# Sandwich-norm transformer block: rotary attention and a top-1 routed expert feed-forward

A Trainium2 kernel in raw Bass, and a series of changes to it. Each change is traced through the code, then its result is given.

The kernel normalises `x`, runs rotary self-attention over 64 (batch, head pair) steps, adds the normalised result to `x`, and routes each token to one of 8 experts. Five engine queues run side by side and are ordered only by the semaphores written in the code. Attention alternates two buffers by `r`, and the `ffn` buffers take over the SBUF space of the `attn` buffers after `s_free`. Tokens are scattered by expert into 39 slots of 128 rows, and a slot loop of 13 passes of three slots carries them from load through transpose, first matmul, Relu and second matmul to the store in `z_sorted`. A gather then brings the rows back for the gated sum, the last layer norm and the residual.

## The inputs

The reference program's inputs, by name, type and shape:

~~~text
L0_attn_x: float32 [8, 512, 128]
L0_attn_ln_gamma: float32 [128]
L0_attn_ln_beta: float32 [128]
L0_attn_w_qkv: float32 [128, 3072]
L0_attn_w_out: float32 [1024, 128]
L0_ffn_centroids: float32 [8, 128]
L0_ffn_ln_g: float32 [8, 128]
L0_ffn_ln_b: float32 [8, 128]
L0_ffn_w1: float32 [8, 512, 128]
L0_ffn_b1: float32 [8, 512]
L0_ffn_w2: float32 [8, 128, 512]
L0_ffn_b2: float32 [8, 128]
~~~

## The kernel

This version passes the check below.

~~~python
from contextlib import ExitStack
import numpy as np
import concourse.bass as bass
from concourse import mybir
F32 = mybir.dt.float32
F32R = mybir.dt.float32r
I32 = mybir.dt.int32
U32 = mybir.dt.uint32
ALU = mybir.AluOpType
ACT = mybir.ActivationFunctionType
AX = mybir.AxisListType
B, N, D = 8, 512, 128
H, DH = 16, 64
E, F = 8, 512
P = 128
EPS = 1e-5
SCALE = DH ** -0.5
NP = H // 2
PAIRS = B * NP
KT = N // P
TILES = B * KT
HALF = DH // 2
WC = 4 * P
SLOTS = TILES + E - 1
FC = F // P
def sandwich_program(nc, x, wqk, wv, wo, rope, gb, cent_t, eg, eb, w1t, b1, w2t, b2, out):
    xs_sorted = nc.dram_tensor("xs_sorted", (SLOTS * P, D), F32, kind="Internal").ap()
    xt_whole = nc.dram_tensor("xt_whole", (B, P, N), F32, kind="Internal").ap()
    z_sorted = nc.dram_tensor("z_sorted", (SLOTS * P, D), F32, kind="Internal").ap()
    ctx = ExitStack()
    with ctx:
        def sem(name):
            return ctx.enter_context(nc.semaphore(name))
        def keep(name, shape, dt=F32):
            return ctx.enter_context(nc.sbuf_tensor(name, shape, dt))
        acc = keep("acc", [P, TILES, D])
        ident = keep("ident", [P, P])
        ones = keep("ones", [P, P])
        gbs = keep("gbs", [P, 2])
        small = keep("small", [P, 6, TILES])
        minus_half = keep("minus_half", [P, TILES])
        attn = ExitStack()
        def at(name, shape, dt=F32):
            return attn.enter_context(nc.sbuf_tensor(name, shape, dt))
        probs = at("probs", [P, 2, 2, KT, N])
        xt_hi = at("xt_hi", [P, B * N], F32R)
        xt_lo = at("xt_lo", [P, B * N], F32R)
        wqk_all = at("wqk_all", [P, NP, 2 * WC], F32R)
        wqk_st = at("wqk_st", [P, 2, 2 * WC], F32R)
        wv_st = at("wv_st", [P, 2, 2 * DH])
        wo_st = at("wo_st", [P, 2, D])
        xt_st = at("xt_st", [P, 2, N])
        kk = at("kk", [P, 2, 2, 2, N], F32R)
        qq = at("qq", [P, 2, 2, 2, N], F32R)
        vals = at("vals", [P, 2, KT, 2 * DH])
        psums = at("psums", [P, 2, 2, N])
        rope_c = at("rope_c", [P, 2, N])
        rope_s = at("rope_s", [P, 2, N])
        roped = at("roped", [P, 2, N])
        cs = at("cs", [P, 3, N])
        mxp = at("mxp", [P, P])
        rden = at("rden", [P, N])
        onorm = at("onorm", [P, N])
        xin = probs[:, 0].rearrange("p h k n -> p (h k n)").rearrange("p (t d) -> p t d", d=D)
        xsq = probs[:, 1].rearrange("p h k n -> p (h k n)").rearrange("p (t d) -> p t d", d=D)
        xt = probs[:, 1].rearrange("p h k n -> p (h k n)")
        w_land = psums[:, :].rearrange("p r h n -> p (r h) n")
        LAND = 4
        attn.close()
        ffn = ExitStack()
        def ff(name, shape, dt=F32):
            return ffn.enter_context(nc.sbuf_tensor(name, shape, dt))
        x1 = ff("x1", [P, TILES, D])
        xs = ff("xs", [P, TILES, D])
        xh = ff("xh", [P, TILES, D])
        tmp = ff("tmp", [P, TILES, D])
        w1s = ff("w1s", [P, E, F])
        w2s = ff("w2s", [P, E, FC, D])
        b1s = ff("b1s", [P, E, F])
        b2s = ff("b2s", [P, E, D])
        egb = ff("egb", [P, 2, E])
        cts = ff("cts", [P, E])
        upper = ff("upper", [P, P])
        iota8 = ff("iota8", [P, E])
        iota128 = ff("iota128", [P, TILES])
        iotas = ff("iotas", [P, SLOTS])
        aff = ff("aff", [P, TILES, E])
        oh = ff("oh", [P, TILES, E])
        ra = ff("ra", [P, TILES, E])
        rb = ff("rb", [P, TILES, E])
        tot = ff("tot", [P, TILES, E])
        cmp = ff("cmp", [P, E, TILES])
        ex = ff("ex", [P, 6, E])
        tcmp = ff("tcmp", [P, SLOTS, E])
        texp = ff("texp", [P, SLOTS])
        texp_i = ff("texp_i", [P, SLOTS], I32)
        rt = ff("rt", [P, 6, TILES])
        pos = ff("pos", [P, TILES], U32)
        zeros = ff("zeros", [P, D])
        row_in = ff("row_in", [P, 3, D])
        xte = ff("xte", [P, 3, P])
        hrow = ff("hrow", [P, 3, F])
        hcol = ff("hcol", [P, 3, FC, P])
        zrow = ff("zrow", [P, 3, D])
        ffn.close()
        bank = [ctx.enter_context(nc.psum_tensor(f"bank{i}", [P, 512], F32)) for i in range(4)]
        st_ps = ctx.enter_context(nc.psum_tensor("st_ps", [P, 2, N], F32))
        mx_ps = ctx.enter_context(nc.psum_tensor("mx_ps", [P, 2, N], F32))
        scr0, scr1, o_ps, aux_ps = bank
        z_ps = [mx_ps[:, 0, 0:D], mx_ps[:, 1, 0:D], st_ps[:, 0, 0:D]]
        s_x = sem("s_x")
        s_const = sem("s_const")
        s_w = [sem(f"s_w{i}") for i in range(4)]
        s_gconst = sem("s_gconst")
        s_vc = sem("s_vc")
        s_pc = sem("s_pc")
        s_sq = sem("s_sq")
        s_sqin = sem("s_sqin")
        s_var = sem("s_var")
        s_rstd = sem("s_rstd")
        s_norm = sem("s_norm")
        s_tr = sem("s_tr")
        s_xt = sem("s_xt")
        s_xhi = sem("s_xhi")
        s_xlo = sem("s_xlo")
        s_xtw = sem("s_xtw")
        s_whi = sem("s_whi")
        s_wlo = sem("s_wlo")
        s_wdma = sem("s_wdma")
        stage_in = [sem("stage_in0"), sem("stage_in1")]
        wo_in = [sem("wo_in0"), sem("wo_in1")]
        pe_proj = sem("pe_proj")
        rope_read = sem("rope_read")
        rope_added = sem("rope_added")
        hi_done = sem("hi_done")
        lo_done = sem("lo_done")
        v_read = sem("v_read")
        max_mm = sem("max_mm")
        max_read = sem("max_read")
        t_done = sem("t_done")
        mask_done = sem("mask_done")
        st_mm = sem("st_mm")
        exp_done = sem("exp_done")
        av_done = sem("av_done")
        pool_sum = sem("pool_sum")
        den_mm = sem("den_mm")
        den_read = sem("den_read")
        o_read = sem("o_read")
        out_mm = sem("out_mm")
        out_read = sem("out_read")
        s_free = sem("s_free")
        s_fw = sem("s_fw")
        s_fx = sem("s_fx")
        s_zero = sem("s_zero")
        s_xsT = sem("s_xsT")
        s_xsTc = sem("s_xsTc")
        s_aff = sem("s_aff")
        s_mx = sem("s_mx")
        s_ea = sem("s_ea")
        s_oh = sem("s_oh")
        s_rank = sem("s_rank")
        s_route = sem("s_route")
        s_scat = sem("s_scat")
        fin = [sem(f"fin{i}") for i in range(3)]
        ft = [sem(f"ft{i}") for i in range(3)]
        fxt = [sem(f"fxt{i}") for i in range(3)]
        fh = [sem(f"fh{i}") for i in range(3)]
        fhb = [sem(f"fhb{i}") for i in range(3)]
        fht = [sem(f"fht{i}") for i in range(3)]
        fhr = [sem(f"fhr{i}") for i in range(3)]
        fz = [sem(f"fz{i}") for i in range(3)]
        fzb = [sem(f"fzb{i}") for i in range(3)]
        fout = [sem(f"fout{i}") for i in range(3)]
        s_gath = sem("s_gath")
        s_res = sem("s_res")
        s_out = sem("s_out")
        def ge(eng, s, v):
            if isinstance(v, int) and v <= 0:
                return
            eng.wait_ge(s, v)
        def pairs(eng, step):
            for n in (0, 1):
                step(n, 0, n, (n + 1) // NP, max(n - 1, 0) // NP)
            with eng.Fori(1, PAIRS // 2 - 1) as m:
                step(2 * m, m, 0, m // (NP // 2), (m - 1) // (NP // 2))
                step(2 * m + 1, m, 1, (m + 1) // (NP // 2), m // (NP // 2))
            for n in (PAIRS - 2, PAIRS - 1):
                step(n, n // 2, n % 2, (n + 1) // NP, (n - 1) // NP)
        x_t = x.rearrange("b (k p) d -> p (b k) d", p=P)
        out_t = out.rearrange("b (k p) d -> p (b k) d", p=P)
        block = ctx.enter_context(nc.Block())
        LN_ATT = (0, 1)
        LN_MID = (2, 3, 4)
        LN_END = (5,)
        @block.sync
        def _(sp):
            sp.dma_start(xin, x_t).then_inc(s_x, 16)
            sp.dma_start(cs[:, :, :], rope.rearrange("c p n -> p c n")).then_inc(s_const, 16)
            sp.dma_start(gbs[:, :], gb).then_inc(s_const, 16)
            for p in range(NP):
                ge(sp, s_whi, p - LAND + 1)
                ge(sp, s_wlo, p - LAND + 1)
                sp.dma_start(w_land[:, p % LAND, :], wqk[p]).then_inc(s_w[p % LAND], 16)
            sp.wait_ge(s_xt, B)
            sp.dma_start(xt_whole.rearrange("b p n -> p b n"), xt.rearrange("p (b n) -> p b n", b=B)).then_inc(s_xtw, 16)
            sp.wait_ge(s_xtw, 16)
            sp.wait_ge(s_whi, NP)
            sp.wait_ge(s_wlo, NP)
            def stage(n, half, r, b, p, first):
                if not first:
                    sp.wait_ge(pe_proj, 5 * n - 5)
                sp.dma_start(wqk_st[:, r, :].bitcast(F32), wqk_all[:, p, :].bitcast(F32)).then_inc(stage_in[r], 16)
                sp.dma_start(wv_st[:, r, :], wv[p]).then_inc(stage_in[r], 16)
                sp.dma_start(xt_st[:, r, :], xt_whole[bass.ds(b, 1), :, :].rearrange("o p n -> p (o n)")).then_inc(stage_in[r], 16)
                if not first:
                    sp.wait_ge(out_mm, n - 1)
                sp.dma_start(wo_st[:, r, :], wo[p]).then_inc(wo_in[r], 16)
            for n in (0, 1):
                stage(n, 0, n, 0, n, True)
            with sp.Fori(1, PAIRS // 2) as m:
                b = m // (NP // 2)
                p = (m % (NP // 2)) * 2
                stage(2 * m, m, 0, b, p, False)
                stage(2 * m + 1, m, 1, b, p + 1, False)
            sp.wait_ge(s_free, 1)
            sp.dma_start(w1s[:, :, :], w1t.rearrange("e d f -> d e f")).then_inc(s_fw, 16)
            sp.dma_start(w2s[:, :, :, :], w2t.rearrange("e (c p) d -> p e c d", p=P)).then_inc(s_fw, 16)
            sp.dma_start(b1s[:, :, :], b1.rearrange("(o e) f -> o e f", o=1).to_broadcast([P, E, F])).then_inc(s_fw, 16)
            sp.dma_start(b2s[:, :, :], b2.rearrange("(o e) f -> o e f", o=1).to_broadcast([P, E, D])).then_inc(s_fw, 16)
            sp.dma_start(egb[:, 0, :], eg).then_inc(s_fw, 16)
            sp.dma_start(egb[:, 1, :], eb).then_inc(s_fw, 16)
            sp.dma_start(cts[:, :], cent_t).then_inc(s_fw, 16)
            sp.dma_start(x1[:, :, :], x_t).then_inc(s_fx, 16)
            sp.wait_ge(s_gconst, 4)
            sp.dma_start(xs_sorted.rearrange("(s p) d -> p s d", p=P),
                         zeros[:, :].rearrange("p (o d) -> p o d", o=1).to_broadcast([P, SLOTS, D])).then_inc(s_zero, 16)
            sp.wait_ge(s_scat, 16 * TILES)
            with sp.Fori(0, SLOTS // 3) as m:
                for u in range(3):
                    ge(sp, ft[u], m)
                    sp.dma_start(row_in[:, u, :], xs_sorted[bass.ds((3 * m + u) * P, P), :]).then_inc(fin[u], 16)
            for u in range(3):
                sp.wait_ge(fout[u], 16 * (SLOTS // 3))
            sp.wait_ge(s_res, 1)
            sp.dma_start(out_t, tmp[:, :, :]).then_inc(s_out, 16)
            sp.wait_ge(s_out, 16)
        @block.gpsimd
        def _(pool):
            g = nc.gpsimd
            chain = [0]
            def link(ins):
                chain[0] += 1
                ins.then_inc(s_pc, 1)
                pool.wait_ge(s_pc, chain[0])
            g.memset(ident[:, :], 0.0)
            link(g.memset(ones[:, :], 1.0))
            g.affine_select(out=ident[:, :], in_=ident[:, :], compare_op=ALU.not_equal, fill=1.0,
                            base=0, pattern=[[-1, P]], channel_multiplier=1).then_inc(s_gconst, 1)
            g.memset(minus_half[:, :], -0.5).then_inc(s_gconst, 1)
            g.memset(mxp[:, :], 0.0).then_inc(s_gconst, 1)
            pool.wait_ge(s_gconst, 3)
            def rstd(i):
                pool.wait_ge(s_var, i + 1)
                g.tensor_tensor(small[:, 2, :], small[:, 1, :], minus_half[:, :], ALU.pow).then_inc(s_rstd, 1)
            def low_weights(p):
                pool.wait_ge(s_whi, p + 1)
                g.tensor_tensor(wqk_all[:, p, WC:2 * WC], w_land[:, p % LAND, :], wqk_all[:, p, 0:WC].bitcast(F32),
                                ALU.subtract).then_inc(s_wlo, 1)
            for p in range(LAND):
                low_weights(p)
            for i in LN_ATT:
                rstd(i)
            for p in range(LAND, NP):
                low_weights(p)
            for b in range(B):
                pool.wait_ge(s_xhi, b + 1)
                g.tensor_tensor(xt_lo[:, b * N:(b + 1) * N], xt[:, b * N:(b + 1) * N],
                                xt_hi[:, b * N:(b + 1) * N].bitcast(F32), ALU.subtract).then_inc(s_xlo, 1)
            def add_rope(j):
                for t in range(2):
                    pool.wait_ge(rope_read, 4 * j + 2 * t + 2)
                    ge(pool, hi_done, 6 * (j - 1) + 4 + 2 * t)
                    ge(pool, lo_done, 4 * (j - 1) + 2 + 2 * t)
                    g.tensor_tensor(roped[:, t, :], rope_c[:, t, :], rope_s[:, t, :], ALU.add)\
                     .then_inc(rope_added, 1)
            def step(n, half, r, bn, bp):
                if not (isinstance(n, int) and n == PAIRS - 1):
                    add_rope(n + 1)
                ge(pool, den_mm, n - 1)
                for i in range(6):
                    h, kt = i % 2, i // 2 + 1
                    pool.wait_ge(exp_done, 8 * n + 2 * kt + h + 1)
                    if kt > 1:
                        pool.wait_ge(pool_sum, 6 * n + i - 1)
                    first = probs[:, r, h, 0, :] if kt == 1 else psums[:, r, h, :]
                    g.tensor_tensor(psums[:, r, h, :], first, probs[:, r, h, kt, :], ALU.add)\
                     .then_inc(pool_sum, 1)
            add_rope(0)
            pairs(pool, step)
            pool.wait_ge(s_free, 1)
            g.memset(zeros[:, :], 0.0).then_inc(s_gconst, 1)
            link(g.memset(upper[:, :], 1.0))
            g.affine_select(out=upper[:, :], in_=upper[:, :], compare_op=ALU.is_gt, fill=0.0,
                            base=0, pattern=[[1, P]], channel_multiplier=-1).then_inc(s_gconst, 1)
            g.iota(iota8[:, :], [[1, E]], base=0, channel_multiplier=0,
                   allow_small_or_imprecise_dtypes=True).then_inc(s_gconst, 1)
            g.iota(iota128[:, :], [[P, TILES]], base=0, channel_multiplier=0,
                   allow_small_or_imprecise_dtypes=True).then_inc(s_gconst, 1)
            g.iota(iotas[:, :], [[1, SLOTS]], base=0, channel_multiplier=0,
                   allow_small_or_imprecise_dtypes=True).then_inc(s_gconst, 1)
            for i in LN_MID:
                rstd(i)
            pool.wait_ge(s_zero, 16)
            pool.wait_ge(s_route, 1)
            for t in range(TILES):
                g.indirect_dma_start(out=xs_sorted, out_offset=bass.IndirectOffsetOnAxis(ap=pos[:, t:t + 1], axis=0),
                                     in_=xh[:, t, :], in_offset=None).then_inc(s_scat, 16)
            for u in range(3):
                pool.wait_ge(fout[u], 16 * (SLOTS // 3))
            pool.wait_ge(s_scat, 16 * TILES)
            for t in range(TILES):
                g.indirect_dma_start(out=xh[:, t, :], out_offset=None, in_=z_sorted,
                                     in_offset=bass.IndirectOffsetOnAxis(ap=pos[:, t:t + 1], axis=0)).then_inc(s_gath, 16)
            for i in LN_END:
                rstd(i)
        @block.scalar
        def _(act):
            a = nc.scalar
            def squares(i, dst, src):
                act.wait_ge(s_sqin, i + 1)
                a.activation(dst, src, ACT.Square).then_inc(s_sq, 1)
            def high_weights(p):
                act.wait_ge(s_w[p % LAND], 16 * (p // LAND + 1))
                a.activation(wqk_all[:, p, 0:WC], w_land[:, p % LAND, :], ACT.Copy).then_inc(s_whi, 1)
            for p in range(LAND):
                high_weights(p)
            for i in LN_ATT:
                squares(i, xsq, xin)
            for p in range(LAND, NP):
                high_weights(p)
            for b in range(B):
                act.wait_ge(s_xt, b + 1)
                a.activation(xt_hi[:, b * N:(b + 1) * N], xt[:, b * N:(b + 1) * N], ACT.Copy).then_inc(s_xhi, 1)
            def copy_v(j, r):
                act.wait_ge(pe_proj, 5 * j + 5)
                ge(act, av_done, j - 1)
                a.activation(vals[:, r].rearrange("p k d -> p (k d)"), scr0[:, :], ACT.Copy).then_inc(v_read, 1)
            def split_q(j, r):
                act.wait_ge(rope_added, 2 * j + 1)
                ge(act, st_mm, 8 * (j - 1))
                for h in range(2):
                    src = roped[h * DH:(h + 1) * DH, 0, :]
                    a.activation(qq[0:DH, r, 0, h, :], src, ACT.Copy).then_inc(hi_done, 1)
                    a.activation(qq[DH:P, r, 0, h, :], src, ACT.Copy).then_inc(hi_done, 1)
            def split_k(j, r):
                act.wait_ge(rope_added, 2 * j + 2)
                for h in range(2):
                    rows = slice(h * DH, (h + 1) * DH)
                    for c in range(2):
                        ins = a.activation(kk[rows, r, c, h, :], roped[rows, 1, :], ACT.Copy)
                    ins.then_inc(hi_done, 1)
            def exps(n, r, kt):
                for h in range(2):
                    act.wait_ge(st_mm, 8 * n + 2 * kt + h + 1)
                    if kt == 0 and h == 0:
                        ge(act, av_done, n - 1)
                        ge(act, pool_sum, 6 * (n - 1))
                    a.activation(probs[:, r, h, kt, :], st_ps[:, h, :], ACT.Exp, scale=SCALE).then_inc(exp_done, 1)
            def step(n, half, r, bn, bp):
                more = not (isinstance(n, int) and n == PAIRS - 1)
                if more:
                    copy_v(n + 1, 1 - r)
                exps(n, r, 0)
                if more:
                    split_q(n + 1, 1 - r)
                exps(n, r, 1)
                if more:
                    split_k(n + 1, 1 - r)
                exps(n, r, 2)
                exps(n, r, 3)
            act.wait_ge(s_xtw, 16)
            split_q(0, 0)
            split_k(0, 0)
            copy_v(0, 0)
            pairs(act, step)
            for i in LN_MID:
                squares(i, tmp[:, :, :], (acc, xs, xh)[i - LN_MID[0]][:, :, :])
            act.wait_ge(s_mx, 1)
            a.activation(rt[:, 1, :], rt[:, 0, :], ACT.Exp, scale=-1.0).then_inc(s_ea, 1)
            with act.Fori(0, SLOTS // 3) as m:
                for u in range(3):
                    act.wait_ge(fht[u], m + 1)
                    ge(act, fz[u], m)
                    a.activation(hcol[:, u].rearrange("p c t -> p (c t)"), bank[u][:, :], ACT.Relu).then_inc(fhr[u], 1)
                for u in range(3):
                    act.wait_ge(fzb[u], m + 1)
                    act.dma_start(z_sorted[bass.ds((3 * m + u) * P, P), :], zrow[:, u, :]).then_inc(fout[u], 16)
            for i in LN_END:
                squares(i, tmp[:, :, :], xh[:, :, :])
        @block.vector
        def _(dve):
            v = nc.vector
            chain = [0]
            def link(ins):
                chain[0] += 1
                ins.then_inc(s_vc, 1)
                dve.wait_ge(s_vc, chain[0])
            def wide(col):
                return small[:, col, :].rearrange("p (t o) -> p t o", o=1).to_broadcast([P, TILES, D])
            def layernorm(i, dst, src, sq):
                link(v.tensor_reduce(small[:, 0, :], src, AX.X, ALU.add))
                link(v.tensor_scalar(small[:, 0, :], small[:, 0, :], 1.0 / D, None, ALU.mult))
                v.tensor_tensor(dst, src, wide(0), ALU.subtract).then_inc(s_sqin, 1)
                dve.wait_ge(s_sq, i + 1)
                link(v.tensor_reduce(small[:, 1, :], sq, AX.X, ALU.add))
                v.tensor_scalar(small[:, 1, :], small[:, 1, :], 1.0 / D, EPS, ALU.mult, ALU.add).then_inc(s_var, 1)
                dve.wait_ge(s_rstd, i + 1)
                link(v.tensor_tensor(dst, dst, wide(2), ALU.mult))
            link(v.memset(acc[:, :, :], 0.0))
            dve.wait_ge(s_x, 16)
            for i in LN_ATT:
                layernorm(i, xin, xin, xsq)
            v.engine_nop().then_inc(s_norm, 1)
            dve.wait_ge(s_const, 32)
            for b in range(B):
                dve.wait_ge(s_tr, b + 1)
                v.tensor_scalar(xt[:, b * N:(b + 1) * N], bank[b % 4][:, :], gbs[:, 0:1], gbs[:, 1:2],
                                ALU.mult, ALU.add).then_inc(s_xt, 1)
            for r in range(2):
                link(v.memset(kk[DH:P, r, 1, 0, :].bitcast(F32), 0.0))
                link(v.memset(kk[0:DH, r, 1, 1, :].bitcast(F32), 0.0))
                link(v.memset(kk[DH:DH + KT, r, 1, 0, :].bitcast(F32), 1.0))
                link(v.memset(kk[0:KT, r, 1, 1, :].bitcast(F32), 1.0))
            def rope_products(j, t):
                dve.wait_ge(pe_proj, 5 * j + 2 * t + 1)
                ge(dve, rope_added, 2 * j - 1 + t)
                v.tensor_tensor(rope_c[:, t, :], scr0[:, :], cs[:, 0, :], ALU.mult).then_inc(rope_read, 1)
                dve.wait_ge(pe_proj, 5 * j + 2 * t + 2)
                v.tensor_tensor(rope_s[:, t, :], scr1[:, :], cs[:, 1, :], ALU.mult).then_inc(rope_read, 1)
            def lay_max(j, r):
                dve.wait_ge(t_done, j + 1)
                ge(dve, st_mm, 8 * (j - 1))
                for h, rows in ((0, slice(DH, P)), (1, slice(0, DH))):
                    v.tensor_tensor(qq[rows, r, 1, h, :].rearrange("p (k n) -> p k n", k=KT),
                                    aux_ps[rows, 0:P].rearrange("p (o n) -> p o n", o=1).to_broadcast([DH, KT, P]),
                                    cs[rows, 2, :].rearrange("p (k n) -> p k n", k=KT), ALU.mult)\
                     .then_inc(mask_done, 1)
            def low_parts(j, r):
                dve.wait_ge(hi_done, 6 * j + 4)
                ge(dve, st_mm, 8 * (j - 1))
                for h in range(2):
                    rows = slice(h * DH, (h + 1) * DH)
                    v.tensor_tensor(qq[rows, r, 1, h, :], roped[rows, 0, :], qq[rows, r, 0, h, :].bitcast(F32),
                                    ALU.subtract).then_inc(lo_done, 1)
                dve.wait_ge(hi_done, 6 * j + 6)
                for h in range(2):
                    rows = slice(h * DH, (h + 1) * DH)
                    under = slice((1 - h) * DH, (2 - h) * DH)
                    v.tensor_tensor(kk[under, r, 0, h, :], roped[rows, 1, :], kk[rows, r, 0, h, :].bitcast(F32),
                                    ALU.subtract).then_inc(lo_done, 1)
            def maxima(j):
                ge(dve, t_done, j)
                for qt in range(KT):
                    dve.wait_ge(max_mm, 4 * j + qt + 1)
                    v.tensor_reduce(mxp[:, :].rearrange("p (h c) -> p h c", h=2)[:, :, qt],
                                    mx_ps[:, :, :], AX.X, ALU.max).then_inc(max_read, 1)
            def normalise(n):
                dve.wait_ge(den_mm, n + 1)
                v.reciprocal(rden[:, :], aux_ps[:, :]).then_inc(den_read, 1)
                dve.wait_ge(den_read, n + 1)
                dve.wait_ge(av_done, n + 1)
                ge(dve, out_mm, n)
                v.tensor_tensor(onorm[:, :], o_ps[:, :], rden[:, :], ALU.mult).then_inc(o_read, 1)
            def add_out(n, b):
                dve.wait_ge(out_mm, n + 1)
                ge(dve, out_read, n)
                here = acc[:, :, :].rearrange("p t d -> p (t d)")[:, bass.ds(b * N, N)]
                v.tensor_tensor(here, here, scr1[:, :], ALU.add).then_inc(out_read, 1)
            def step(n, half, r, bn, bp):
                more = not (isinstance(n, int) and n == PAIRS - 1)
                before = not (isinstance(n, int) and n == 0)
                if more:
                    rope_products(n + 1, 0)
                lay_max(n, r)
                if more:
                    rope_products(n + 1, 1)
                if before:
                    normalise(n - 1)
                    add_out(n - 1, bp)
                if more:
                    low_parts(n + 1, 1 - r)
                    maxima(n + 1)
            rope_products(0, 0)
            rope_products(0, 1)
            low_parts(0, 0)
            dve.wait_ge(s_gconst, 3)
            maxima(0)
            pairs(dve, step)
            normalise(PAIRS - 1)
            add_out(PAIRS - 1, B - 1)
            dve.wait_ge(out_read, PAIRS)
            v.engine_nop().then_inc(s_free, 1)
            i = LN_MID[0]
            layernorm(i, acc[:, :, :], acc[:, :, :], tmp[:, :, :])
            dve.wait_ge(s_fx, 16)
            link(v.tensor_tensor(x1[:, :, :], x1[:, :, :], acc[:, :, :], ALU.add))
            layernorm(i + 1, xs[:, :, :], x1[:, :, :], tmp[:, :, :])
            v.engine_nop().then_inc(s_norm, 1)
            layernorm(i + 2, xh[:, :, :], xs[:, :, :], tmp[:, :, :])
            for c in range(B):
                dve.wait_ge(s_xsT, c + 1)
                v.tensor_copy(tmp[:, 4 * c:4 * c + 4, :].rearrange("p t d -> p (t d)"), bank[c % 4][:, :]).then_inc(s_xsTc, 1)
            dve.wait_ge(s_aff, 1)
            dve.wait_ge(s_gconst, 8)
            link(v.tensor_copy(aff[:, :, :].rearrange("p t e -> p (t e)"), mx_ps[:, 0, 0:TILES * E]))
            mx = rt[:, 0, :]
            v.tensor_reduce(mx, aff[:, :, :], AX.X, ALU.max).then_inc(s_mx, 1)
            dve.wait_ge(s_mx, 1)
            def over_e(ap):
                return ap.rearrange("p (t o) -> p t o", o=1).to_broadcast([P, TILES, E])
            def over_t(ap):
                return ap.rearrange("p (o e) -> p o e", o=1).to_broadcast([P, TILES, E])
            link(v.tensor_tensor(ra[:, :, :], aff[:, :, :], over_e(mx), ALU.is_lt))
            link(v.tensor_scalar(ra[:, :, :], ra[:, :, :], float(2 * E), None, ALU.mult))
            link(v.tensor_tensor(ra[:, :, :], ra[:, :, :], over_t(iota8[:, :]), ALU.add))
            link(v.tensor_reduce(rt[:, 2, :], ra[:, :, :], AX.X, ALU.min))
            v.tensor_tensor(oh[:, :, :], over_t(iota8[:, :]), over_e(rt[:, 2, :]), ALU.is_equal).then_inc(s_oh, 1)
            dve.wait_ge(s_ea, 1)
            link(v.tensor_scalar(rt[:, 3, :], rt[:, 1, :], 1.0, None, ALU.add))
            link(v.reciprocal(rt[:, 3, :], rt[:, 3, :]))
            link(v.tensor_scalar(rt[:, 4, :], rt[:, 3, :], -1.0, 1.0, ALU.mult, ALU.add))
            dve.wait_ge(s_rank, 1)
            link(v.tensor_copy(tot[:, :, :].rearrange("p t e -> p (t e)"), mx_ps[:, 1, 0:TILES * E]))
            link(v.tensor_copy(ra[:, :, :], tot[:, :, :]))
            src, dst, s = ra, rb, 1
            while s < TILES:
                link(v.tensor_tensor(dst[:, s:, :], src[:, s:, :], src[:, :TILES - s, :], ALU.add))
                link(v.tensor_copy(dst[:, :s, :], src[:, :s, :]))
                src, dst, s = dst, src, 2 * s
            count = src[:, TILES - 1, :]
            link(v.tensor_tensor(cmp[:, :, :], count.rearrange("p (e o) -> p e o", o=1).to_broadcast([P, E, TILES]),
                                 iota128[:, :].rearrange("p (o t) -> p o t", o=1).to_broadcast([P, E, TILES]), ALU.is_gt))
            link(v.tensor_reduce(ex[:, 0, :], cmp[:, :, :], AX.X, ALU.add))
            link(v.tensor_copy(ex[:, 1, :], ex[:, 0, :]))
            ea, eb_, s = 1, 2, 1
            while s < E:
                link(v.tensor_tensor(ex[:, eb_, s:], ex[:, ea, s:], ex[:, ea, :E - s], ALU.add))
                link(v.tensor_copy(ex[:, eb_, :s], ex[:, ea, :s]))
                ea, eb_, s = eb_, ea, 2 * s
            link(v.tensor_tensor(ex[:, 3, :], ex[:, ea, :], ex[:, 0, :], ALU.subtract))
            link(v.tensor_scalar(ex[:, 3, :], ex[:, 3, :], float(P), None, ALU.mult))
            link(v.tensor_tensor(dst[:, :, :], src[:, :, :], tot[:, :, :], ALU.subtract))
            link(v.tensor_tensor(dst[:, :, :], dst[:, :, :], mx_ps[:, 0, 0:TILES * E].rearrange("p (t e) -> p t e", e=E), ALU.add))
            link(v.tensor_tensor(dst[:, :, :], dst[:, :, :], over_t(ex[:, 3, :]), ALU.add))
            link(v.tensor_tensor(dst[:, :, :], dst[:, :, :], oh[:, :, :], ALU.mult))
            link(v.tensor_reduce(rt[:, 5, :], dst[:, :, :], AX.X, ALU.add))
            link(v.tensor_copy(pos[:, :], rt[:, 5, :]))
            link(v.tensor_tensor(tcmp[:, :, :], ex[:, ea, :].rearrange("p (o e) -> p o e", o=1).to_broadcast([P, SLOTS, E]),
                                 iotas[:, :].rearrange("p (s o) -> p s o", o=1).to_broadcast([P, SLOTS, E]), ALU.is_le))
            link(v.tensor_reduce(texp[:, :], tcmp[:, :, :], AX.X, ALU.add))
            link(v.tensor_scalar(texp[:, :], texp[:, :], float(E - 1), None, ALU.min))
            v.tensor_copy(texp_i[:, :], texp[:, :]).then_inc(s_route, 1)
            dve.wait_ge(s_route, 1)
            dve.wait_ge(s_fw, 16 * 7)
            with dve.Fori(0, SLOTS // 3) as m:
                e = [dve.value_load(texp_i[0:1, bass.ds(3 * m + u, 1)], min_val=0, max_val=E - 1) for u in range(3)]
                for u in range(3):
                    dve.wait_ge(ft[u], m + 1)
                    ge(dve, fh[u], m)
                    v.tensor_scalar(xte[:, u, :], bank[u][:, 0:P], egb[:, 0, bass.ds(e[u], 1)],
                                    egb[:, 1, bass.ds(e[u], 1)], ALU.mult, ALU.add).then_inc(fxt[u], 1)
                for u in range(3):
                    dve.wait_ge(fh[u], m + 1)
                    v.tensor_tensor(hrow[:, u, :], bank[u][:, :], b1s[:, bass.ds(e[u], 1), :].rearrange("p o f -> p (o f)"),
                                    ALU.add).then_inc(fhb[u], 1)
                for u in range(3):
                    dve.wait_ge(fz[u], m + 1)
                    ge(dve, fout[u], 16 * m)
                    v.tensor_tensor(zrow[:, u, :], z_ps[u], b2s[:, bass.ds(e[u], 1), :].rearrange("p o f -> p (o f)"),
                                    ALU.add).then_inc(fzb[u], 1)
            dve.wait_ge(s_gath, 16 * TILES)
            link(v.tensor_tensor(xh[:, :, :], xh[:, :, :], xs[:, :, :], ALU.add))
            link(v.tensor_tensor(xh[:, :, :], xh[:, :, :], rt[:, 3, :].rearrange("p (t o) -> p t o", o=1).to_broadcast([P, TILES, D]), ALU.mult))
            link(v.tensor_tensor(xs[:, :, :], xs[:, :, :], rt[:, 4, :].rearrange("p (t o) -> p t o", o=1).to_broadcast([P, TILES, D]), ALU.mult))
            link(v.tensor_tensor(xh[:, :, :], xh[:, :, :], xs[:, :, :], ALU.add))
            layernorm(LN_END[0], xh[:, :, :], xh[:, :, :], tmp[:, :, :])
            v.tensor_tensor(tmp[:, :, :], xh[:, :, :], x1[:, :, :], ALU.add).then_inc(s_res, 1)
        @block.tensor
        def _(pe):
            t = nc.tensor
            pe.wait_ge(s_gconst, 3)
            pe.wait_ge(s_norm, 1)
            for b in range(B):
                ge(pe, s_xt, b - 3)
                for k in range(KT):
                    ins = t.transpose(bank[b % 4][:, k * P:(k + 1) * P], xin[:, KT * b + k, :], ident[:, :])
                ins.then_inc(s_tr, 1)
            pe.wait_ge(s_xt, B)
            pe.wait_ge(s_xhi, B)
            pe.wait_ge(s_xlo, B)
            def qk_cols(r, part, kind, swapped):
                c0 = part * WC + (2 * kind + swapped) * P
                return wqk_st[:, r, c0:c0 + P]
            def project(j, r, b, kind, swapped):
                ps = scr1 if swapped else scr0
                cols = bass.ds(b * N, N)
                t.matmul(ps[:, :], qk_cols(r, 1, kind, swapped), xt_hi[:, cols], start=True, stop=False)
                t.matmul(ps[:, :], qk_cols(r, 0, kind, swapped), xt_lo[:, cols], start=False, stop=False)
                t.matmul(ps[:, :], qk_cols(r, 0, kind, swapped), xt_hi[:, cols], start=False, stop=True)\
                 .then_inc(pe_proj, 1)
            def project_q(j, half, r, b):
                pe.wait_ge(stage_in[r], 48 * (half + 1))
                ge(pe, v_read, j)
                project(j, r, b, 0, False)
                ge(pe, out_read, j - 2)
                ge(pe, rope_read, 4 * j)
                project(j, r, b, 0, True)
            def project_k(j, r, b):
                pe.wait_ge(rope_read, 4 * j + 1)
                project(j, r, b, 1, False)
                pe.wait_ge(rope_read, 4 * j + 2)
                project(j, r, b, 1, True)
            def project_v(j, r):
                pe.wait_ge(rope_read, 4 * j + 3)
                for k in range(KT):
                    ins = t.matmul(scr0[:, k * P:(k + 1) * P], xt_st[:, r, k * P:(k + 1) * P], wv_st[:, r, :],
                                   start=True, stop=True)
                ins.then_inc(pe_proj, 1)
            def max_scores(j, r, qt):
                if qt == 0:
                    pe.wait_ge(hi_done, 6 * j + 6)
                    pe.wait_ge(lo_done, 4 * j + 4)
                ge(pe, max_read, 4 * j + qt)
                for place, h in ((0, 1), (1, 0)):
                    ins = t.matmul(mx_ps[:, place, :], qq[:, r, 0, h, qt * P:(qt + 1) * P], kk[:, r, 0, h, :],
                                   start=True, stop=True)
                ins.then_inc(max_mm, 1)
            def turn_max(j):
                pe.wait_ge(max_read, 4 * j + 4)
                ge(pe, den_read, j - 1)
                t.transpose(aux_ps[:, 0:P], mxp[:, :], ident[:, :]).then_inc(t_done, 1)
            def scores(n, r, kt):
                if kt == 0:
                    pe.wait_ge(mask_done, 2 * n + 2)
                for h in range(2):
                    ge(pe, exp_done, 8 * n + 2 * kt + h - 1)
                    ks = slice(kt * P, (kt + 1) * P)
                    t.matmul(st_ps[:, h, :], kk[:, r, 0, h, ks], qq[:, r, 0, h, :], start=True, stop=False)
                    t.matmul(st_ps[:, h, :], kk[:, r, 1, h, ks], qq[:, r, 1, h, :], start=False, stop=True)\
                     .then_inc(st_mm, 1)
            def weigh(n, r, kt):
                if kt == 0:
                    pe.wait_ge(v_read, n + 1)
                    ge(pe, o_read, n)
                pe.wait_ge(exp_done, 8 * n + 2 * kt + 2)
                for h in range(2):
                    ins = t.matmul(o_ps[h * DH:(h + 1) * DH, :], vals[:, r, kt, h * DH:(h + 1) * DH],
                                   probs[:, r, h, kt, :], start=(kt == 0), stop=(kt == KT - 1))
                if kt == KT - 1:
                    ins.then_inc(av_done, 1)
            def denominators(n, r, laid):
                pe.wait_ge(mask_done, laid)
                pe.wait_ge(pool_sum, 6 * n + 6)
                for h in range(2):
                    ins = t.matmul(aux_ps[h * DH:(h + 1) * DH, :], ones[:, 0:DH], psums[:, r, h, :], start=True, stop=True)
                ins.then_inc(den_mm, 1)
            def project_out(n, half, r, roped_reads):
                pe.wait_ge(o_read, n + 1)
                pe.wait_ge(wo_in[r], 16 * (half + 1))
                pe.wait_ge(rope_read, roped_reads)
                ge(pe, out_read, n)
                for k in range(KT):
                    ins = t.matmul(scr1[:, k * P:(k + 1) * P], onorm[:, k * P:(k + 1) * P], wo_st[:, r, :],
                                   start=True, stop=True)
                ins.then_inc(out_mm, 1)
            def step(n, half, r, bn, bp):
                more = not (isinstance(n, int) and n == PAIRS - 1)
                before = not (isinstance(n, int) and n == 0)
                nhalf, phalf = half + r, half + r - 1
                if more:
                    project_q(n + 1, nhalf, 1 - r, bn)
                turn_max(n)
                if more:
                    project_k(n + 1, 1 - r, bn)
                if before:
                    denominators(n - 1, 1 - r, 2 * n + 2)
                if more:
                    project_v(n + 1, 1 - r)
                scores(n, r, 0)
                scores(n, r, 1)
                if before:
                    project_out(n - 1, phalf, 1 - r, 4 * n + 8 if more else 4 * PAIRS)
                weigh(n, r, 0)
                scores(n, r, 2)
                weigh(n, r, 1)
                scores(n, r, 3)
                weigh(n, r, 2)
                if more:
                    max_scores(n + 1, 1 - r, 0)
                weigh(n, r, 3)
                if more:
                    for qt in range(1, KT):
                        max_scores(n + 1, 1 - r, qt)
            project_q(0, 0, 0, 0)
            project_k(0, 0, 0)
            project_v(0, 0)
            for qt in range(KT):
                max_scores(0, 0, qt)
            pairs(pe, step)
            last = PAIRS - 1
            denominators(last, last % 2, 2 * PAIRS)
            project_out(last, last // 2, last % 2, 4 * PAIRS)
            pe.wait_ge(s_norm, 2)
            pe.wait_ge(out_read, PAIRS)
            for c in range(B):
                ge(pe, s_xsTc, c - 3)
                for k in range(KT):
                    ins = t.transpose(bank[c % 4][:, k * P:(k + 1) * P], xs[:, KT * c + k, :], ident[:, :])
                ins.then_inc(s_xsT, 1)
            pe.wait_ge(s_xsTc, B)
            pe.wait_ge(s_fw, 16 * 7)
            for c in range(TILES):
                ins = t.matmul(mx_ps[:, 0, c * E:(c + 1) * E], tmp[:, c, :], cts[:, :], start=True, stop=True)
            ins.then_inc(s_aff, 1)
            pe.wait_ge(s_oh, 1)
            pe.wait_ge(s_gconst, 8)
            ohf = oh[:, :, :].rearrange("p t e -> p (t e)")
            t.matmul(mx_ps[:, 0, 0:TILES * E], upper[:, :], ohf, start=True, stop=True)
            t.matmul(mx_ps[:, 1, 0:TILES * E], ones[:, :], ohf, start=True, stop=True).then_inc(s_rank, 1)
            pe.wait_ge(s_route, 1)
            with pe.Fori(0, SLOTS // 3) as m:
                e = [pe.value_load(texp_i[0:1, bass.ds(3 * m + u, 1)], min_val=0, max_val=E - 1) for u in range(3)]
                for u in range(3):
                    pe.wait_ge(fin[u], 16 * (m + 1))
                    ge(pe, fhr[u], m)
                    t.transpose(bank[u][:, 0:P], row_in[:, u, :], ident[:, :]).then_inc(ft[u], 1)
                for u in range(3):
                    pe.wait_ge(fxt[u], m + 1)
                    t.matmul(bank[u][:, :], xte[:, u, :], w1s[:, bass.ds(e[u], 1), :].rearrange("p o f -> p (o f)"),
                             start=True, stop=True).then_inc(fh[u], 1)
                for u in range(3):
                    pe.wait_ge(fhb[u], m + 1)
                    for c in range(FC):
                        ins = t.transpose(bank[u][:, c * P:(c + 1) * P], hrow[:, u, c * P:(c + 1) * P], ident[:, :])
                    ins.then_inc(fht[u], 1)
                for u in range(3):
                    pe.wait_ge(fhr[u], m + 1)
                    ge(pe, fzb[u], m)
                    for c in range(FC):
                        ins = t.matmul(z_ps[u], hcol[:, u, c, :],
                                       w2s[:, bass.ds(e[u], 1), c, :].rearrange("p o d -> p (o d)"), start=(c == 0), stop=(c == FC - 1))
                    ins.then_inc(fz[u], 1)
def rope_constants():
    inv_freq = (1.0 / 10000.0 ** (np.arange(0, DH, 2, dtype=np.float32) / np.float32(DH))).astype(np.float32)
    at = np.maximum(np.arange(N) - 1, 0).astype(np.float32)
    angle = at[None, :] * inv_freq[:, None]
    cos, sin = np.cos(angle), np.sin(angle)
    tables = np.zeros((3, P, N), np.float32)
    tables[0] = np.tile(cos, (4, 1))
    tables[1] = np.concatenate([-sin, sin, -sin, sin])
    for k in range(KT):
        tables[2, k, k * P:(k + 1) * P] = -1.0
        tables[2, DH + k, k * P:(k + 1) * P] = -1.0
    return tables
def kernel(L0_attn_x, L0_attn_ln_gamma, L0_attn_ln_beta, L0_attn_w_qkv, L0_attn_w_out, L0_ffn_centroids,
           L0_ffn_ln_g, L0_ffn_ln_b, L0_ffn_w1, L0_ffn_b1, L0_ffn_w2, L0_ffn_b2):
    import concourse.bacc as bacc
    from concourse.bass_utils import run_bass_kernel_spmd
    w = np.asarray(L0_attn_w_qkv).reshape(D, 3, NP, 2, DH)
    swap = np.concatenate([w[..., HALF:], w[..., :HALF]], axis=-1)
    both = np.stack([w[:, 0:2], swap[:, 0:2]], axis=2)
    arrays = {
        "x": np.asarray(L0_attn_x),
        "wqk": both.transpose(3, 0, 1, 2, 4, 5).reshape(NP, D, WC),
        "wv": w[:, 2].transpose(1, 0, 2, 3).reshape(NP, D, 2 * DH),
        "wo": np.asarray(L0_attn_w_out).reshape(NP, 2 * DH, D),
        "rope": rope_constants(),
        "gb": np.stack([np.asarray(L0_attn_ln_gamma), np.asarray(L0_attn_ln_beta)], axis=1),
        "cent_t": np.asarray(L0_ffn_centroids).T,
        "eg": np.asarray(L0_ffn_ln_g).T,
        "eb": np.asarray(L0_ffn_ln_b).T,
        "w1t": np.asarray(L0_ffn_w1).transpose(0, 2, 1),
        "b1": np.asarray(L0_ffn_b1),
        "w2t": np.asarray(L0_ffn_w2).transpose(0, 2, 1),
        "b2": np.asarray(L0_ffn_b2),
    }
    arrays = {"in_" + k: np.ascontiguousarray(a) for k, a in arrays.items()}
    nc = bacc.Bacc("TRN2", target_bir_lowering=False, num_devices=1)
    args = [nc.dram_tensor(k, a.shape, mybir.dt.from_np(a.dtype), kind="ExternalInput").ap() for k, a in arrays.items()]
    args.append(nc.dram_tensor("out", (B, N, D), F32, kind="ExternalOutput").ap())
    sandwich_program(nc, *args)
    return run_bass_kernel_spmd(nc, [arrays], core_ids=[0]).results[0]["out"]
~~~

## The check

Each version is built for the chip and then run in the instruction-level simulator with its race detector on. The run must end, and the outputs must be finite and agree with the reference within bounds. A version can fail by a data race (a PSUM bank conflict among them), a semaphore race, a deadlock, NaN or inf, wrong values, a read of memory that it has not written, or a refusal by the build. The simulator fills memory that was never written with NaN and refuses most reads of bytes that still belong to an earlier tile.

## Change 1, to the kernel above

~~~diff
--- before.py
+++ after.py
@@ -186,6 +186,10 @@
                 step(2 * m + 1, m, 1, (m + 1) // (NP // 2), m // (NP // 2))
             for n in (PAIRS - 2, PAIRS - 1):
                 step(n, n // 2, n % 2, (n + 1) // NP, (n - 1) // NP)
+        def slots(eng, step):
+            step(0)
+            with eng.Fori(1, SLOTS // 3) as m:
+                step(m)
         x_t = x.rearrange("b (k p) d -> p (b k) d", p=P)
         out_t = out.rearrange("b (k p) d -> p (b k) d", p=P)
         block = ctx.enter_context(nc.Block())
@@ -235,10 +239,11 @@
             sp.dma_start(xs_sorted.rearrange("(s p) d -> p s d", p=P),
                          zeros[:, :].rearrange("p (o d) -> p o d", o=1).to_broadcast([P, SLOTS, D])).then_inc(s_zero, 16)
             sp.wait_ge(s_scat, 16 * TILES)
-            with sp.Fori(0, SLOTS // 3) as m:
+            def three_tiles(m):
                 for u in range(3):
                     ge(sp, ft[u], m)
                     sp.dma_start(row_in[:, u, :], xs_sorted[bass.ds((3 * m + u) * P, P), :]).then_inc(fin[u], 16)
+            slots(sp, three_tiles)
             for u in range(3):
                 sp.wait_ge(fout[u], 16 * (SLOTS // 3))
             sp.wait_ge(s_res, 1)
@@ -378,7 +383,6 @@
                     split_k(n + 1, 1 - r)
                 exps(n, r, 2)
                 exps(n, r, 3)
-            act.wait_ge(s_xtw, 16)
             split_q(0, 0)
             split_k(0, 0)
             copy_v(0, 0)
@@ -562,7 +566,7 @@
             v.tensor_copy(texp_i[:, :], texp[:, :]).then_inc(s_route, 1)
             dve.wait_ge(s_route, 1)
             dve.wait_ge(s_fw, 16 * 7)
-            with dve.Fori(0, SLOTS // 3) as m:
+            def three_tiles(m):
                 e = [dve.value_load(texp_i[0:1, bass.ds(3 * m + u, 1)], min_val=0, max_val=E - 1) for u in range(3)]
                 for u in range(3):
                     dve.wait_ge(ft[u], m + 1)
@@ -578,6 +582,7 @@
                     ge(dve, fout[u], 16 * m)
                     v.tensor_tensor(zrow[:, u, :], z_ps[u], b2s[:, bass.ds(e[u], 1), :].rearrange("p o f -> p (o f)"),
                                     ALU.add).then_inc(fzb[u], 1)
+            slots(dve, three_tiles)
             dve.wait_ge(s_gath, 16 * TILES)
             link(v.tensor_tensor(xh[:, :, :], xh[:, :, :], xs[:, :, :], ALU.add))
             link(v.tensor_tensor(xh[:, :, :], xh[:, :, :], rt[:, 3, :].rearrange("p (t o) -> p t o", o=1).to_broadcast([P, TILES, D]), ALU.mult))
@@ -728,7 +733,7 @@
             t.matmul(mx_ps[:, 0, 0:TILES * E], upper[:, :], ohf, start=True, stop=True)
             t.matmul(mx_ps[:, 1, 0:TILES * E], ones[:, :], ohf, start=True, stop=True).then_inc(s_rank, 1)
             pe.wait_ge(s_route, 1)
-            with pe.Fori(0, SLOTS // 3) as m:
+            def three_tiles(m):
                 e = [pe.value_load(texp_i[0:1, bass.ds(3 * m + u, 1)], min_val=0, max_val=E - 1) for u in range(3)]
                 for u in range(3):
                     pe.wait_ge(fin[u], 16 * (m + 1))
@@ -750,6 +755,7 @@
                         ins = t.matmul(z_ps[u], hcol[:, u, c, :],
                                        w2s[:, bass.ds(e[u], 1), c, :].rearrange("p o d -> p (o d)"), start=(c == 0), stop=(c == FC - 1))
                     ins.then_inc(fz[u], 1)
+            slots(pe, three_tiles)
 def rope_constants():
     inv_freq = (1.0 / 10000.0 ** (np.arange(0, DH, 2, dtype=np.float32) / np.float32(DH))).astype(np.float32)
     at = np.maximum(np.arange(N) - 1, 0).astype(np.float32)
~~~

The slot loops of the sync, vector and tensor queues run through a new helper `slots`, which peels the first pass, and the scalar queue's wait on `s_xtw` before `split_q(0, 0)` is removed. Two things are to be checked: whether the store reading `xt` is ordered before `exps` overwrites `probs[:, 1]`, and whether peeled queues keep semaphore counts matching the scalar queue's `Fori`.

The store into `xt_whole` reads `xt`, which is `probs[:, 1]`, and raises `s_xtw`. The sync queue executes `sp.wait_ge(s_xtw, 16)` before its first `stage`, so every load that raises `stage_in` is issued after that store has completed. `exps` first writes `probs[:, 1]` at `n` 1, behind a wait for `st_mm` at 9. The score matmuls that raise `st_mm` stand on the tensor queue behind `pe.wait_ge(stage_in[r], 48 * (half + 1))`, which needs three of those loads. The store is thus ordered before the overwrite without the scalar queue's wait on `s_xtw`.

`slots` runs `step(0)` and then `Fori(1, 13)`, which is 1 + 12 = 13 passes, as many as the scalar queue's `Fori(0, SLOTS // 3)`. At the integer 0, `ge` leaves out only waits for 0, which any count meets. Per `u`, `fht`, `fz` and `fzb` reach 13, and the scalar queue needs at most 13, 12 and 13. It returns `fhr` at 13 and `fout` at 208, the highest counts awaited.

Verdict: it passes the check.

Result: the version passed the check.

## Change 2, on top of change 1

~~~diff
--- before.py
+++ after.py
@@ -383,6 +383,7 @@
                     split_k(n + 1, 1 - r)
                 exps(n, r, 2)
                 exps(n, r, 3)
+            act.wait_ge(s_xtw, 16)
             split_q(0, 0)
             split_k(0, 0)
             copy_v(0, 0)
@@ -391,7 +392,7 @@
                 squares(i, tmp[:, :, :], (acc, xs, xh)[i - LN_MID[0]][:, :, :])
             act.wait_ge(s_mx, 1)
             a.activation(rt[:, 1, :], rt[:, 0, :], ACT.Exp, scale=-1.0).then_inc(s_ea, 1)
-            with act.Fori(0, SLOTS // 3) as m:
+            def three_tiles(m):
                 for u in range(3):
                     act.wait_ge(fht[u], m + 1)
                     ge(act, fz[u], m)
@@ -399,6 +400,7 @@
                 for u in range(3):
                     act.wait_ge(fzb[u], m + 1)
                     act.dma_start(z_sorted[bass.ds((3 * m + u) * P, P), :], zrow[:, u, :]).then_inc(fout[u], 16)
+            slots(act, three_tiles)
             for i in LN_END:
                 squares(i, tmp[:, :, :], xh[:, :, :])
         @block.vector
~~~

The scalar queue's wait on `s_xtw` returns before `split_q(0, 0)`, and its slot loop becomes `three_tiles`, called through `slots`. Two things are to be checked: whether the peeled pass and `Fori(1, SLOTS // 3)` together raise `fhr` and `fout` once per pass for every slot, and whether the `fz` wait still protects `hcol[:, u]` from being overwritten before its matmuls have read it.

`slots` calls `three_tiles(0)` and then loops `m` from 1 to 12, so the scalar body runs for 13 passes. Each pass adds 1 to every `fhr[u]` and 16 to every `fout[u]`, ending at 13 and 208. On these two the tensor queue waits at most for `fhr[u]` at 13, the vector queue for `fout[u]` at 192, and the sync and gpsimd queues need `fout[u]` at 208. The index `3 * m + u` covers 0 to 38, each of the 39 slots once. The returned wait needs `s_xtw` at 16, which the `xt_whole` store supplies.

The Relu of pass `m` overwrites `hcol[:, u]`, whose earlier readers are the four matmuls of pass `m - 1`. The last of the four carries `ins.then_inc(fz[u], 1)`. The TensorE page of the Trainium skill says matmuls complete in program order, so `fz[u]` at `m` shows that all four are done. Pass 0 emits no such wait and has no earlier reader. The first looped pass has `m` 1 and waits for 1, so the buffer is protected in both forms.

Verdict: it passes the check.

Result: the version passed the check.

## Change 3, on top of change 2

~~~diff
--- before.py
+++ after.py
@@ -239,11 +239,10 @@
             sp.dma_start(xs_sorted.rearrange("(s p) d -> p s d", p=P),
                          zeros[:, :].rearrange("p (o d) -> p o d", o=1).to_broadcast([P, SLOTS, D])).then_inc(s_zero, 16)
             sp.wait_ge(s_scat, 16 * TILES)
-            def three_tiles(m):
+            with sp.Fori(0, SLOTS // 3) as m:
                 for u in range(3):
                     ge(sp, ft[u], m)
                     sp.dma_start(row_in[:, u, :], xs_sorted[bass.ds((3 * m + u) * P, P), :]).then_inc(fin[u], 16)
-            slots(sp, three_tiles)
             for u in range(3):
                 sp.wait_ge(fout[u], 16 * (SLOTS // 3))
             sp.wait_ge(s_res, 1)
~~~

The sync queue's slot loads return from `three_tiles` and `slots` to `with sp.Fori(0, SLOTS // 3) as m:`, while the other three queues keep the peeled form. Two things are to be checked: whether `fin[u]` reaches `16 * (m + 1)` for the tensor queue's peeled and looped passes alike, and whether the wait on `ft[u]` still keeps `row_in[:, u, :]` intact until its transpose has read it.

The sync loop `with sp.Fori(0, SLOTS // 3) as m:` makes 13 passes, each adding 16 to every `fin[u]`, 208 in all. The tensor queue waits for 16 in its peeled pass and for `16 * (m + 1)` at `m` 1 to 12, which is 32 to 208. Pass `m` of either form meets the load of slot `3 * m + u`. In the sync queue's first pass `m` is a loop variable, so `ge` emits a wait for `ft[u]` at 0, which is met at once.

The load of pass `m` overwrites `row_in[:, u, :]`, whose earlier reader is the transpose of pass `m - 1`. That transpose carries `.then_inc(ft[u], 1)`, so `ft[u]` at `m` means it has completed. It had itself waited for `fin[u]` at `16 * m`, so one load at most is in flight on each `fin[u]`. The DMA page of the Trainium skill says that the full 16 means all data has landed, but that a wait can pass early where two transfers in flight share a semaphore, so each full 16 here means the row block has landed.

Verdict: it passes the check.

Result: the version passed the check.

## Change 4, to the kernel above

~~~diff
--- before.py
+++ after.py
@@ -747,7 +747,7 @@
                     pe.wait_ge(fhr[u], m + 1)
                     ge(pe, fzb[u], m)
                     for c in range(FC):
-                        ins = t.matmul(z_ps[u], hcol[:, u, c, :],
+                        ins = t.matmul(mx_ps[:, 0, u * P:(u + 1) * P], hcol[:, u, c, :],
                                        w2s[:, bass.ds(e[u], 1), c, :].rearrange("p o d -> p (o d)"), start=(c == 0), stop=(c == FC - 1))
                     ins.then_inc(fz[u], 1)
 def rope_constants():
~~~

The second feed-forward matmul of the slot loop now writes `mx_ps[:, 0, u * P:(u + 1) * P]` instead of `z_ps[u]`. Two things are to be checked: whether the vector queue's add into `zrow` reads, for each `u`, the PSUM columns those matmuls wrote, and whether no tensor write to the bank of `mx_ps[:, 0]` can run while the vector queue reads that bank.

`z_ps` is `[mx_ps[:, 0, 0:D], mx_ps[:, 1, 0:D], st_ps[:, 0, 0:D]]`, and the vector queue's add into `zrow` still reads `z_ps[u]`. The matmuls now write columns 0:128, 128:256 and 256:384 of `mx_ps[:, 0]`. Only `u` 0 matches. `u` 1 reads old counts from the `ones` matmul and `u` 2 reads old attention scores. Those adds come behind the one for `u` 0, and their wrong values show only in the output, so the next fault is met first.

`mx_ps[:, 0]` is 512 fp32 per partition, 2048 bytes, one bank. In pass 0 the add for `u` 0 waits for `fz[0]` at 1 and then reads that bank. The tensor queue meanwhile proceeds to `u` 1 and `u` 2, whose waits are `fhr[1]`, `fhr[2]` at 1 and `fzb[1]`, `fzb[2]` at 0. The Relus of this pass raise `fhr` without waiting for any add into `zrow`, so nothing holds these writes until the read ends. The PSUM page of the Trainium skill counts two engines in one bank and quadrant as a collision even on disjoint columns, so the accesses race.

Verdict: it fails with a data race.

Result: the version failed with a data race.

~~~text
PsumBankConflict: PSUM bank conflict (core 0): DVE READ(mx_ps) and the earlier PE WRITE(mx_ps) both use PSUM bank 6, partitions 0-31, and nothing orders them: the earlier instruction is PE instruction #3647 and engine DVE is only synchronized with PE instructions through #3640. Two engines may not access one 2048-byte PSUM bank within the same 32-partition quadrant at the same time, reads included and whether or not their bytes overlap (here partitions 0-127 on PE and 0-127 on DVE): the bank is one single-ported RAM per partition and the hardware does not arbitrate. On trn2 the NEFF runs to completion and NRT reports TRAINIUM_NC_ERROR_TYPE_PSUM_COLLISION (NRT_EXEC_COMPLETED_WITH_ERR, code 1004), a colliding read can return corrupted data and a colliding Activation or DVE write is mostly dropped; measured for every pairing of a PE write, an Activation read or write and a DVE read or write in one block, clean across quadrants and across banks. Order the two with a semaphore wait, or put them on different banks. (neuron-cc's scheduler fences such pairs, in a pass concourse does not run; Tile serializes the accesses to each PSUM bank.)
[cut]
~~~
